# A change to a kernel

A Trainium2 kernel in raw Bass. Each change is traced through the code before it is run; then its result is given, and at the end why.

## The inputs

From the reference program:

~~~python
kernel_name = 'mk_dlrm_tower_d1_rec_r8_48d76f'
~~~

The reference program's inputs, by name, type and shape:

~~~text
dense_ctx: float32 [1024, 16]
ids: int32 [1024, 40]
tbl_0: float32 [1250, 64]
tbl_1: float32 [1250, 64]
tbl_2: float32 [1250, 64]
tbl_3: float32 [1000, 64]
tbl_4: float32 [125000, 64]
tbl_5: float32 [125000, 64]
tbl_6: float32 [1250, 64]
tbl_7: float32 [125000, 64]
tbl_8: float32 [1250, 64]
tbl_9: float32 [12500, 64]
tbl_10: float32 [12500, 64]
tbl_11: float32 [1250, 64]
tbl_12: float32 [12500, 64]
tbl_13: float32 [1000, 64]
tbl_14: float32 [12500, 64]
tbl_15: float32 [12500, 64]
tbl_16: float32 [12500, 64]
tbl_17: float32 [1000, 64]
tbl_18: float32 [12500, 64]
tbl_19: float32 [1000, 64]
tbl_20: float32 [1250, 64]
tbl_21: float32 [1000, 64]
tbl_22: float32 [1250, 64]
tbl_23: float32 [1250, 64]
tbl_24: float32 [1250, 64]
tbl_25: float32 [1250, 64]
tbl_26: float32 [1250, 64]
tbl_27: float32 [1000, 64]
tbl_28: float32 [1250, 64]
tbl_29: float32 [1250, 64]
tbl_30: float32 [1000, 64]
tbl_31: float32 [1250, 64]
tbl_32: float32 [1250, 64]
tbl_33: float32 [1250, 64]
tbl_34: float32 [1000, 64]
tbl_35: float32 [1250, 64]
tbl_36: float32 [1250, 64]
tbl_37: float32 [1000, 64]
tbl_38: float32 [1000, 64]
tbl_39: float32 [1000, 64]
W_top1: float32 [796, 512]
b_top1: float32 [512]
W_top2: float32 [512, 256]
b_top2: float32 [256]
W_top3: float32 [256, 1]
L0_rec_kernel: float32 [64, 780, 64]
~~~

## The kernel

This version passes the check below.

~~~python
from contextlib import ExitStack
import numpy as np
import concourse.bass as bass
from concourse import mybir
P = 128
FIELDS, EMBED, BATCH = 40, 64, 1024
DENSE, HID1, HID2 = 16, 512, 256
BLOCKS = FIELDS // 2
HALF = 512
HALVES = BATCH // HALF
BTILES = BATCH // P
QUAD = 4
GROUP = 16 * QUAD
CHUNK = 4
STEP_COLS = 2 * P
TABLE_ROWS = [1250, 1250, 1250, 1000, 125000, 125000, 1250, 125000, 1250, 12500, 12500, 1250, 12500, 1000,
              12500, 12500, 12500, 1000, 12500, 1000, 1250, 1000, 1250, 1250, 1250, 1250, 1250, 1000, 1250,
              1250, 1000, 1250, 1250, 1250, 1000, 1250, 1250, 1000, 1000, 1000]
HOT_BLOCKS = 2
HOT_FIELDS = 2 * HOT_BLOCKS
HOT_TILES = -(-min(TABLE_ROWS) // P)
SMALL = [f for f in range(FIELDS) if TABLE_ROWS[f] <= HOT_TILES * P][:HOT_FIELDS]
ORDER = SMALL + [f for f in range(FIELDS) if f not in SMALL]
RAW_RING, X_RING, Y_RING = 4, 2, 8
R_RING, HL_RING = 3, 2
def pair_index(i, j):
    return i * (2 * FIELDS - i - 1) // 2 + (j - i - 1)
def plan():
    steps, tiles = [], []
    for n in range(BLOCKS):
        if n % 2:
            steps.append(("diag", n, n, len(tiles)))
            tiles.append([(2 * n - 2, 2 * n - 1), (2 * n, 2 * n + 1)])
        for m in range(n):
            steps.append(("full", n, m, len(tiles)))
            tiles.append([(2 * m, 2 * n), (2 * m + 1, 2 * n)])
            tiles.append([(2 * m, 2 * n + 1), (2 * m + 1, 2 * n + 1)])
    return steps, tiles
STEPS, TILES = plan()
NSTEPS, NTILES = len(STEPS), len(TILES)
CHUNKS = NSTEPS // CHUNK
QUADS = -(-NTILES // QUAD)
GROUPS = -(-NTILES // GROUP)
DENSE_ROW = P - DENSE
SEL = 32 - 2
assert NSTEPS % CHUNK == 0
def z_row(q):
    return q // GROUP, 32 * (q % QUAD) + 2 * ((q % GROUP) // QUAD)
def sum_place(i):
    return QUAD * (i // HALVES) + QUAD + 1 + 2 * (i % HALVES)
AHEAD = 4
def turn_steps():
    first = [next((s for s, x in enumerate(STEPS) if x[1] == n), 0) for n in range(BLOCKS)]
    out = [0, 0]
    for n in range(2, BLOCKS):
        ahead = 0 if n <= 5 else 2 if n < 8 else AHEAD
        out.append(first[n] - ahead)
    return out
TURN = turn_steps()
def split_plan():
    out = [([], [], []) for _ in range(NSTEPS)]
    for n in range(HOT_BLOCKS, BLOCKS):
        first = next((s for s, q in enumerate(STEPS) if q[1] == n), 0)
        for i in range(4):
            piece = (n, i // 2, i % 2)
            s = TURN[n] + LATER + i // 2
            if n < 2:
                out[0][0].append(piece)
            elif n >= SPREAD and s < first and STEPS[s][0] == "full":
                out[s][1 + i % 2].append(piece)
            else:
                out[min(s, first) if n >= SPREAD else TURN[n]][1].append(piece)
    return out
LATER, SPREAD = 1, 8
SPLITS = split_plan()
K_POOL = 12
CALM = 36
PER_STEP = 2
def gather_plan():
    out = [[] for _ in range(NSTEPS)]
    units = [(n, t, f) for n in range(HOT_BLOCKS + RAW_RING, BLOCKS) for t in range(BTILES) for f in range(2)]
    for s in range(NSTEPS):
        while units and TURN[units[0][0] - RAW_RING] <= s and (s < CALM or len(out[s]) < PER_STEP):
            out[s].append(units.pop(0))
    assert not units
    for s, us in enumerate(out):
        assert all(s < TURN[n] or s < CALM for n, _, _ in us)
    return out
GATHERS = gather_plan()
def build(nc, dense_t, ids, hot_ids, hot_tables, tables, w1, b1, w2, b2, w3, kstream, consts, out):
    F32, F32R, I32 = mybir.dt.float32, mybir.dt.float32r, mybir.dt.int32
    ALU, ACT = mybir.AluOpType, mybir.ActivationFunctionType
    with ExitStack() as ctx:
        def sb(name, shape, dt=F32):
            return ctx.enter_context(nc.sbuf_tensor(name, shape, dt))
        def sem(name):
            return ctx.enter_context(nc.semaphore(name))
        cst = sb("cst", [P, P + SEL + 32 + HOT_TILES])
        ident = cst[:, 0:P]
        sel = cst[:, P:P + SEL + 32]
        hot_row = cst[:, P + SEL + 32:]
        idx = sb("idx", [P, BTILES, FIELDS], I32)
        raw = sb("raw", [P, RAW_RING, BTILES, P])
        emb = sb("emb", [P, BLOCKS, BATCH])
        diag_emb = sb("diag_emb", [P, BATCH])
        x = sb("x", [P, X_RING, 2, BATCH], F32R)
        k_raw = sb("k_raw", [P, R_RING, CHUNK, STEP_COLS])
        k_hi = sb("k_hi", [P, HL_RING, CHUNK, STEP_COLS], F32R)
        k_lo = sb("k_lo", [P, HL_RING, CHUNK, STEP_COLS], F32R)
        y = sb("y", [P, Y_RING, BATCH])
        with ExitStack() as early:
            def hot(name, shape, dt=F32):
                return early.enter_context(nc.sbuf_tensor(name, shape, dt))
            hot_raw = hot("hot_raw", [P, 2, HOT_TILES, EMBED])
            hot_idx = hot("hot_idx", [P, 2, BATCH], I32)
            hot_w = hot("hot_w", [P, 2, HOT_TILES, 2 * EMBED], F32R)
            onehot = hot("onehot", [P, 2, BATCH], F32R)
        z = sb("z", [P, GROUPS, BATCH])
        w3_sb = sb("w3_sb", [P, HID2 // P])
        b1_sb = sb("b1_sb", [P, HID1 // P])
        b2_sb = sb("b2_sb", [P, HID2 // P])
        out_sb = y[0:1, 0, :]
        w1_sb = raw[:, :, :, :].rearrange("p r t c -> p (r t c)")[:, 0:GROUPS * HID1].rearrange(
            "p (g n) -> p g n", g=GROUPS)
        w2_sb = emb[:, BLOCKS - 1, :].rearrange("p (k n) -> p k n", n=HID2)
        h1 = emb[:, 0:HID1 // P, :]
        h2 = emb[:, HID1 // P:HID1 // P + HID2 // P, :]
        prod = [ctx.enter_context(nc.psum_tensor(f"prod{i}", [P, BATCH], F32)) for i in range(2)]
        zsum = ctx.enter_context(nc.psum_tensor("zsum", [P, BATCH], F32))
        turned = ctx.enter_context(nc.psum_tensor("turned", [P, BATCH], F32))
        idx_in = sem("idx_in")
        const_in = sem("const_in")
        small_in = sem("small_in")
        w1_in = sem("w1_in")
        w2_in = sem("w2_in")
        gathered = [sem(f"gathered{i}") for i in range(RAW_RING)]
        hot_in = [sem(f"hot_in{i}") for i in range(2)]
        hot_hi = sem("hot_hi")
        hot_lo = sem("hot_lo")
        onehot_ready = sem("onehot_ready")
        onehot_used = sem("onehot_used")
        hot_low_saved = sem("hot_low_saved")
        hot_summed = sem("hot_summed")
        k_in = [sem(f"k_in{i}") for i in range(R_RING)]
        khi_ready = sem("khi_ready")
        klo_ready = sem("klo_ready")
        block_turned = sem("block_turned")
        emb_ready = sem("emb_ready")
        block_saved = sem("block_saved")
        xhi_ready = sem("xhi_ready")
        xlo_ready = sem("xlo_ready")
        prod_ready = sem("prod_ready")
        y_ready = sem("y_ready")
        half_summed = sem("half_summed")
        z_saved = sem("z_saved")
        h_acc = sem("h_acc")
        h_ready = sem("h_ready")
        out_done = sem("out_done")
        def steps_tiles(s):
            return STEPS[s][3] if s < NSTEPS else NTILES
        def tiles_before_block(n):
            return next((STEPS[s][3] for s in range(NSTEPS) if STEPS[s][1] >= n), NTILES)
        block = ctx.enter_context(nc.Block())
        @block.sync
        def _(sp):
            sp.dma_start(idx[:, :, :], ids.rearrange("(t p) f -> p t f", p=P)).then_inc(idx_in, 16)
            sp.dma_start(cst[:, :], consts).then_inc(const_in, 16)
            def load_hot(f):
                if f >= 2:
                    sp.wait_ge(onehot_ready, HOT_TILES * (f - 1))
                sp.dma_start(hot_raw[:, f % 2, :, :], hot_tables[f]).then_inc(hot_in[f % 2], 16)
                sp.dma_start(hot_idx[:, f % 2, :], hot_ids[f, :].partition_broadcast(P)).then_inc(hot_in[f % 2], 16)
            load_hot(0)
            load_hot(1)
            for c in range(CHUNKS):
                if c >= R_RING:
                    sp.wait_ge(klo_ready, c - R_RING + 1)
                for h in range(2):
                    sp.dma_start(k_raw[64 * h:64 * h + 64, c % R_RING, :, :],
                                 kstream[:, c, :, :]).then_inc(k_in[c % R_RING], 16)
                if c == 2:
                    for f in range(2, HOT_FIELDS):
                        load_hot(f)
                    sp.dma_start(w3_sb[:, :], w3).then_inc(small_in, 16)
                    sp.dma_start(b1_sb[:, :], b1).then_inc(small_in, 16)
                    sp.dma_start(b2_sb[:, :], b2).then_inc(small_in, 16)
            sp.wait_ge(block_turned, BLOCKS - HOT_BLOCKS)
            sp.dma_start(w1_sb, w1).then_inc(w1_in, 16)
            sp.dma_start(z[DENSE_ROW:P, GROUPS - 1, :], dense_t).then_inc(small_in, 16)
            sp.wait_ge(xlo_ready, 4 * (BLOCKS - HOT_BLOCKS))
            sp.dma_start(w2_sb, w2).then_inc(w2_in, 16)
            sp.wait_ge(h_ready, 2 * (HID1 // P + HID2 // P) + HALVES)
            sp.dma_start(out, out_sb).then_inc(out_done, 16)
            sp.wait_ge(out_done, 16)
        def split_weights(eng, c):
            eng.wait_ge(khi_ready, c + 1)
            eng.tensor_tensor(k_lo[:, c % HL_RING, :, :], k_raw[:, c % R_RING, :, :],
                              k_hi[:, c % HL_RING, :, :].bitcast(F32), ALU.subtract).then_inc(klo_ready, 1)
        def split_block(n, f, h):
            a, b = slice(64 * f, 64 * f + 64), slice(64 - 64 * f, 128 - 64 * f)
            cols = slice(HALF * h, HALF * (h + 1))
            nc.vector.wait_ge(emb_ready, n + 1)
            nc.vector.wait_ge(xhi_ready, 2 * n + f + 1)
            nc.vector.tensor_tensor(x[b, n % X_RING, f, cols], emb[a, n, cols],
                                    x[a, n % X_RING, f, cols].bitcast(F32), ALU.subtract).then_inc(xlo_ready, 1)
        @block.gpsimd
        def _(pool):
            def gather(n, t, f):
                field = ORDER[2 * n + f]
                pool.indirect_dma_start(
                    raw[:, (n - HOT_BLOCKS) % RAW_RING, t, EMBED * f:EMBED * (f + 1)], None, tables[field],
                    bass.IndirectOffsetOnAxis(ap=idx[:, t, field:field + 1], axis=0),
                ).then_inc(gathered[(n - HOT_BLOCKS) % RAW_RING], 16)
            pool.wait_ge(idx_in, 16)
            for n in range(HOT_BLOCKS, HOT_BLOCKS + RAW_RING):
                for t in range(BTILES):
                    for f in range(2):
                        gather(n, t, f)
            for s in range(NSTEPS):
                c = s // CHUNK + 1
                if s % CHUNK == 2 and max(2, K_POOL) <= c < CHUNKS:
                    split_weights(pool, c)
                for n, t, f in GATHERS[s]:
                    if (t, f) == (0, 0):
                        pool.wait_ge(block_turned, n + 1 - HOT_BLOCKS - RAW_RING)
                    gather(n, t, f)
        @block.tensor
        def _(pe):
            pe.wait_ge(const_in, 16)
            def turn(n):
                slot, turn_no = (n - HOT_BLOCKS) % RAW_RING, (n - HOT_BLOCKS) // RAW_RING
                pe.wait_ge(gathered[slot], 16 * 2 * BTILES * (turn_no + 1))
                if n:
                    pe.wait_ge(block_saved, n)
                for t in range(BTILES):
                    last = pe.transpose(turned[:, P * t:P * (t + 1)], raw[:, slot, t, :], ident)
                last.then_inc(block_turned, 1)
            def look_up(n):
                for f in range(2):
                    i = 2 * n + f
                    if f:
                        pe.wait_ge(hot_summed, n + 1)
                    elif n:
                        pe.wait_ge(block_saved, n)
                    pe.wait_ge(hot_lo, i + 1)
                    for t in range(HOT_TILES):
                        pe.wait_ge(onehot_ready, HOT_TILES * i + t + 1)
                        for h in range(HALVES):
                            cols = slice(HALF * h, HALF * (h + 1))
                            last = pe.matmul(turned[:, cols], hot_w[:, i % 2, t, :], onehot[:, t % 2, cols],
                                             start=(t == 0), stop=(t == HOT_TILES - 1))
                        last.then_inc(onehot_used, 1)
            def product(q, passes):
                if q >= 2:
                    pe.wait_ge(y_ready, q - 1)
                acc = prod[q % 2]
                for i, (w, mov) in enumerate(passes):
                    for h in range(HALVES):
                        last = pe.matmul(acc[:, HALF * h:HALF * (h + 1)], w, mov[:, HALF * h:HALF * (h + 1)],
                                         start=(i == 0), stop=(i == len(passes) - 1))
                last.then_inc(prod_ready, 1)
            def reduce_quad(k, h):
                tiles = range(QUAD * k, min(QUAD * (k + 1), NTILES))
                g, slot = QUAD * k // GROUP, (QUAD * k % GROUP) // QUAD
                if slot == 0 and g:
                    pe.wait_ge(z_saved, HALVES * (g - 1) + h + 1)
                pe.wait_ge(y_ready, tiles[-1] + 1)
                for q in tiles:
                    c = 32 * (q % QUAD)
                    last = pe.matmul(zsum[c:c + 32, HALF * h:HALF * (h + 1)],
                                     sel[:, SEL - 2 * slot:SEL - 2 * slot + 32],
                                     y[:, q % Y_RING, HALF * h:HALF * (h + 1)],
                                     start=(slot == 0), stop=(q + QUAD >= min(NTILES, GROUP * (g + 1))),
                                     tile_position=(0, c))
                last.then_inc(half_summed, 1)
            def reduce_due(q, sums):
                while sum_place(sums) == q:
                    reduce_quad(sums // HALVES, sums % HALVES)
                    sums += 1
                return sums
            look_up(0)
            look_up(1)
            sums = 0
            for s, (kind, n, m, q) in enumerate(STEPS):
                for nn in range(2, BLOCKS):
                    if TURN[nn] == s:
                        turn(nn)
                c = s // CHUNK
                if s % CHUNK == 0:
                    pe.wait_ge(klo_ready, c + 1)
                if s == 0 or STEPS[s - 1][1] != n:
                    if n < HOT_BLOCKS:
                        pe.wait_ge(xhi_ready, 2 * (n + 1))
                    else:
                        pe.wait_ge(xlo_ready, 4 * (n - HOT_BLOCKS + 1))
                hi, lo = (k[:, c % HL_RING, s % CHUNK, :] for k in (k_hi, k_lo))
                if kind == "full":
                    for f in range(2):
                        cols = slice(P * f, P * (f + 1))
                        mov = x[:, n % X_RING, f, :]
                        product(q + f, [(hi[:, cols], mov), (lo[:, cols], mov)])
                        sums = reduce_due(q + f, sums)
                else:
                    passes = []
                    for f in range(2):
                        cols = slice(P * f, P * (f + 1))
                        mov = x[:, (n - 1 + f) % X_RING, 1, :]
                        passes += [(hi[:, cols], mov), (lo[:, cols], mov)]
                    product(q, passes)
                    sums = reduce_due(q, sums)
            while sums < HALVES * QUADS:
                reduce_quad(sums // HALVES, sums % HALVES)
                sums += 1
            pe.wait_ge(small_in, 16 * 4)
            pe.wait_ge(w1_in, 16)
            pe.wait_ge(w2_in, 16)
            banks = [prod[0][:, 0:HALF], prod[0][:, HALF:], prod[1][:, 0:HALF], prod[1][:, HALF:]]
            accs = 0
            def layer(w, src, rows, h, k_tiles, out_rows, need):
                nonlocal accs
                pe.wait_ge(*need)
                if accs >= 4:
                    pe.wait_ge(h_ready, accs - 3)
                for k in range(k_tiles):
                    last = pe.matmul(banks[accs % 4][0:out_rows, :], w[:, k, rows],
                                     src[:, k, HALF * h:HALF * (h + 1)], start=(k == 0), stop=(k == k_tiles - 1))
                last.then_inc(h_acc, 1)
                accs += 1
            for h in range(HALVES):
                for m in range(HID1 // P):
                    layer(w1_sb, z, slice(P * m, P * (m + 1)), h, GROUPS, P, (z_saved, HALVES * (GROUPS - 1) + h + 1))
            for h in range(HALVES):
                for m in range(HID2 // P):
                    layer(w2_sb, h1, slice(P * m, P * (m + 1)), h, HID1 // P, P, (h_ready, HID1 // P * (h + 1)))
            w3_v = w3_sb[:, :].rearrange("p (k o) -> p k o", o=1)
            for h in range(HALVES):
                layer(w3_v, h2, slice(0, 1), h, HID2 // P, 1, (h_ready, 2 * HID1 // P + HID2 // P * (h + 1)))
        @block.scalar
        def _(act):
            def split_k(c):
                act.wait_ge(k_in[c % R_RING], 32 * (c // R_RING + 1))
                if c >= HL_RING:
                    act.wait_ge(prod_ready, steps_tiles(CHUNK * (c - HL_RING + 1)))
                act.copy(k_hi[:, c % HL_RING, :, :], k_raw[:, c % R_RING, :, :]).then_inc(khi_ready, 1)
            def save_block(n):
                act.wait_ge(block_turned, n + 1 - HOT_BLOCKS)
                if n >= X_RING:
                    act.wait_ge(prod_ready, tiles_before_block(n - 1) + (n % 2 == 0))
                act.copy(emb[:, n, :], turned[:, :]).then_inc(emb_ready, 1)
                for f in range(2):
                    rows = slice(64 * f, 64 * f + 64)
                    act.copy(x[rows, n % X_RING, f, :], turned[rows, :]).then_inc(xhi_ready, 1)
                r = slice(64 * (n % 2), 64 * (n % 2) + 64)
                if n >= 2 and n % 2 == 0:
                    act.wait_ge(y_ready, tiles_before_block(n - 1) + 1)
                act.copy(diag_emb[r, :], turned[0:64, :]).then_inc(block_saved, 1)
            def last_sum(i):
                return HALVES * (min(GROUP // QUAD * (i // HALVES + 1), QUADS) - 1) + i % HALVES
            def save_z(i):
                g, h = i // HALVES, slice(HALF * (i % HALVES), HALF * (i % HALVES + 1))
                act.wait_ge(half_summed, last_sum(i) + 1)
                rows = P if g < GROUPS - 1 else DENSE_ROW
                act.copy(z[0:rows, g, h], zsum[0:rows, h]).then_inc(z_saved, 1)
            def split_hot(f):
                act.wait_ge(hot_in[f % 2], 32 * (f // 2 + 1))
                if f >= 2:
                    act.wait_ge(onehot_used, HOT_TILES * (f - 1))
                act.copy(hot_w[:, f % 2, :, 0:EMBED], hot_raw[:, f % 2, :, :]).then_inc(hot_hi, 1)
            def save_hot(n):
                for f in range(2):
                    i = 2 * n + f
                    rows = slice(64 * f, 64 * f + 64)
                    if 1 < i + 1 < HOT_FIELDS:
                        split_hot(i + 1)
                    act.wait_ge(onehot_used, HOT_TILES * (i + 1))
                    act.copy(emb[rows, n, :], turned[64:128, :]).then_inc(hot_low_saved, 1)
                    act.copy(x[:, n % X_RING, f, :], turned[:, :]).then_inc(xhi_ready, 1)
                act.wait_ge(emb_ready, n + 1)
                act.copy(diag_emb[64 * (n % 2):64 * (n % 2) + 64, :], emb[0:64, n, :]).then_inc(block_saved, 1)
            split_hot(0)
            split_hot(1)
            save_hot(0)
            split_k(0)
            save_hot(1)
            split_k(1)
            groups = 0
            for s in range(NSTEPS):
                if s % CHUNK == 2 and s // CHUNK + 1 >= 2 and s // CHUNK + 1 < CHUNKS:
                    split_k(s // CHUNK + 1)
                for nn in range(2, BLOCKS):
                    if TURN[nn] == s:
                        save_block(nn)
                while groups < HALVES * GROUPS and sum_place(last_sum(groups)) < steps_tiles(s + 1):
                    save_z(groups)
                    groups += 1
            while groups < HALVES * GROUPS:
                save_z(groups)
                groups += 1
            banks = [prod[0][:, 0:HALF], prod[0][:, HALF:], prod[1][:, 0:HALF], prod[1][:, HALF:]]
            accs = 0
            for dst, bias, mtiles in ((h1, b1_sb, HID1 // P), (h2, b2_sb, HID2 // P)):
                for h in range(HALVES):
                    for m in range(mtiles):
                        act.wait_ge(h_acc, accs + 1)
                        act.activation(dst[:, m, HALF * h:HALF * (h + 1)], banks[accs % 4], ACT.Relu,
                                       bias=bias[:, m:m + 1]).then_inc(h_ready, 1)
                        accs += 1
            for h in range(HALVES):
                act.wait_ge(h_acc, accs + 1)
                act.copy(out_sb[:, HALF * h:HALF * (h + 1)], banks[accs % 4][0:1, :]).then_inc(h_ready, 1)
                accs += 1
        @block.vector
        def _(dve):
            def multiply(q, e):
                dve.wait_ge(prod_ready, q + 1)
                if q >= Y_RING:
                    dve.wait_ge(half_summed, HALVES * ((q - Y_RING) // QUAD + 1))
                dve.tensor_tensor(y[:, q % Y_RING, :], prod[q % 2][:, :], e, ALU.mult).then_inc(y_ready, 1)
            def add_hot(i):
                rows = slice(64 * (i % 2), 64 * (i % 2) + 64)
                dve.wait_ge(hot_low_saved, i + 1)
                dve.wait_ge(xhi_ready, i + 1)
                dve.tensor_tensor(emb[rows, i // 2, :], turned[0:64, :], emb[rows, i // 2, :],
                                  ALU.add).then_inc(emb_ready if i % 2 else hot_summed, 1)
            dve.wait_ge(const_in, 16)
            for i in range(HOT_FIELDS):
                dve.wait_ge(hot_hi, i + 1)
                dve.tensor_tensor(hot_w[:, i % 2, :, EMBED:], hot_raw[:, i % 2, :, :],
                                  hot_w[:, i % 2, :, 0:EMBED].bitcast(F32), ALU.subtract).then_inc(hot_lo, 1)
                for t in range(HOT_TILES):
                    if i and t == 2:
                        add_hot(i - 1)
                    if HOT_TILES * i + t >= 2:
                        dve.wait_ge(onehot_used, HOT_TILES * i + t - 1)
                    dve.tensor_scalar(onehot[:, t % 2, :], hot_idx[:, i % 2, :], hot_row[:, t:t + 1], None,
                                      ALU.is_equal).then_inc(onehot_ready, 1)
            add_hot(HOT_FIELDS - 1)
            split_weights(dve, 0)
            split_weights(dve, 1)
            for s, (kind, n, m, q) in enumerate(STEPS):
                c = s // CHUNK + 1
                if s % CHUNK == 2 and 2 <= c < min(K_POOL, CHUNKS):
                    split_weights(dve, c)
                for piece in SPLITS[s][1]:
                    split_block(*piece)
                if kind == "full":
                    dve.wait_ge(emb_ready, m + 1)
                    for f in range(2):
                        if f:
                            for piece in SPLITS[s][2]:
                                split_block(*piece)
                        multiply(q + f, emb[:, m, :])
                else:
                    dve.wait_ge(block_saved, n + 1)
                    multiply(q, diag_emb[:, :])
def kernel(**inputs):
    import concourse.bacc as bacc
    from concourse.bass_utils import run_bass_kernel_spmd
    a = {k: np.asarray(v) for k, v in inputs.items()}
    K = a["L0_rec_kernel"]
    kstream = np.zeros((EMBED, NSTEPS, 2, 2, EMBED), K.dtype)
    def weights(i, j):
        a, b = ORDER[i], ORDER[j]
        return K[:, pair_index(a, b)] if a < b else K[:, pair_index(b, a)].T
    for s, (kind, n, m, q) in enumerate(STEPS):
        if kind == "full":
            for f in range(2):
                for r in range(2):
                    kstream[:, s, f, r] = weights(*TILES[q + f][r])
        else:
            for f in range(2):
                kstream[:, s, f, f] = weights(*TILES[q][f])
    kstream = kstream.reshape(EMBED, CHUNKS, CHUNK, STEP_COLS)
    W1 = a["W_top1"]
    w1 = np.zeros((P, GROUPS, HID1), W1.dtype)
    for q, pairs in enumerate(TILES):
        g, row = z_row(q)
        for r in range(2):
            w1[row + r, g] = W1[pair_index(*sorted(ORDER[i] for i in pairs[r]))]
    w1[DENSE_ROW:, GROUPS - 1] = W1[-DENSE:]
    consts = np.zeros((P, P + SEL + 32 + HOT_TILES), np.float32)
    consts[:, P + SEL + 32:] = np.arange(P * HOT_TILES).reshape(P, HOT_TILES)
    hot_tables = np.zeros((HOT_FIELDS, P * HOT_TILES, EMBED), K.dtype)
    for i, f in enumerate(SMALL):
        hot_tables[i, 0:TABLE_ROWS[f]] = a[f"tbl_{f}"]
    consts[:, 0:P] = np.eye(P, dtype=np.float32)
    for r in range(2):
        consts[64 * r:64 * r + 64, P + SEL + r] = 1.0
    def chunks(w, n):
        return np.ascontiguousarray(w.reshape(n, P, -1).transpose(1, 0, 2))
    arrays = {
        "dense_t": np.ascontiguousarray(a["dense_ctx"].T),
        "ids": a["ids"],
        "hot_ids": np.ascontiguousarray(a["ids"].T[SMALL]),
        "hot_tables": hot_tables.reshape(HOT_FIELDS, P, HOT_TILES, EMBED),
        "w1": w1,
        "b1": np.ascontiguousarray(a["b_top1"].reshape(-1, P).T),
        "w2": chunks(a["W_top2"], HID1 // P),
        "b2": np.ascontiguousarray(a["b_top2"].reshape(-1, P).T),
        "w3": np.ascontiguousarray(a["W_top3"].reshape(-1, P).T),
        "kstream": kstream,
        "consts": consts,
    }
    for f in ORDER[HOT_FIELDS:]:
        arrays[f"tbl_{f}"] = a[f"tbl_{f}"]
    nc = bacc.Bacc("TRN2", target_bir_lowering=False, num_devices=1)
    h = {k: nc.dram_tensor(k, v.shape, mybir.dt.from_np(v.dtype), kind="ExternalInput").ap()
         for k, v in arrays.items()}
    out = nc.dram_tensor("out", (BATCH, 1), mybir.dt.float32, kind="ExternalOutput").ap()
    build(nc, h["dense_t"], h["ids"], h["hot_ids"], h["hot_tables"],
          {f: h[f"tbl_{f}"] for f in ORDER[HOT_FIELDS:]}, h["w1"], h["b1"], h["w2"],
          h["b2"], h["w3"], h["kstream"], h["consts"], out.rearrange("b o -> o b"))
    got = run_bass_kernel_spmd(nc, [arrays], core_ids=[0])
    return got.results[0]["out"]
~~~

## The check

Each version is built for the chip and then run in the instruction-level simulator with its race detector on. The run must end, and the outputs must be finite and agree with the reference within bounds. A version can fail by a data race, a semaphore race, a deadlock, NaN or inf, wrong values, a read of memory that it has not written, or a refusal by the build. The simulator fills memory that was never written with NaN and refuses most reads of bytes that still belong to an earlier tile.

## Change 1, to the kernel above

~~~diff
--- before.py
+++ after.py
@@ -22,7 +22,7 @@
 SMALL = [f for f in range(FIELDS) if TABLE_ROWS[f] <= HOT_TILES * P][:HOT_FIELDS]
 ORDER = SMALL + [f for f in range(FIELDS) if f not in SMALL]
 RAW_RING, X_RING, Y_RING = 4, 2, 8
-R_RING, HL_RING = 3, 2
+R_RING, HL_RING = 2, 2
 def pair_index(i, j):
     return i * (2 * FIELDS - i - 1) // 2 + (j - i - 1)
 def plan():
@@ -49,31 +49,20 @@
 def sum_place(i):
     return QUAD * (i // HALVES) + QUAD + 1 + 2 * (i % HALVES)
 AHEAD = 4
+LOW = 3
+MID = 6
 def turn_steps():
     first = [next((s for s, x in enumerate(STEPS) if x[1] == n), 0) for n in range(BLOCKS)]
     out = [0, 0]
     for n in range(2, BLOCKS):
-        ahead = 0 if n <= 5 else 2 if n < 8 else AHEAD
+        ahead = 0 if n <= LOW else 2 if n < MID else AHEAD
         out.append(first[n] - ahead)
     return out
 TURN = turn_steps()
-def split_plan():
-    out = [([], [], []) for _ in range(NSTEPS)]
-    for n in range(HOT_BLOCKS, BLOCKS):
-        first = next((s for s, q in enumerate(STEPS) if q[1] == n), 0)
-        for i in range(4):
-            piece = (n, i // 2, i % 2)
-            s = TURN[n] + LATER + i // 2
-            if n < 2:
-                out[0][0].append(piece)
-            elif n >= SPREAD and s < first and STEPS[s][0] == "full":
-                out[s][1 + i % 2].append(piece)
-            else:
-                out[min(s, first) if n >= SPREAD else TURN[n]][1].append(piece)
-    return out
-LATER, SPREAD = 1, 8
-SPLITS = split_plan()
-K_POOL = 12
+LO_LATER = 1
+LOW_AT = [min(TURN[n] + LO_LATER, next((s for s, q in enumerate(STEPS) if q[1] == n), 0)) for n in range(BLOCKS)]
+X_POOL = 5
+K_POOL = 10
 CALM = 36
 PER_STEP = 2
 def gather_plan():
@@ -104,6 +93,7 @@
         emb = sb("emb", [P, BLOCKS, BATCH])
         diag_emb = sb("diag_emb", [P, BATCH])
         x = sb("x", [P, X_RING, 2, BATCH], F32R)
+        low = sb("low", [P, BATCH], F32R)
         k_raw = sb("k_raw", [P, R_RING, CHUNK, STEP_COLS])
         k_hi = sb("k_hi", [P, HL_RING, CHUNK, STEP_COLS], F32R)
         k_lo = sb("k_lo", [P, HL_RING, CHUNK, STEP_COLS], F32R)
@@ -139,6 +129,7 @@
         hot_lo = sem("hot_lo")
         onehot_ready = sem("onehot_ready")
         onehot_used = sem("onehot_used")
+        looked = [turned, prod[0], prod[1]]
         hot_low_saved = sem("hot_low_saved")
         hot_summed = sem("hot_summed")
         k_in = [sem(f"k_in{i}") for i in range(R_RING)]
@@ -148,6 +139,8 @@
         emb_ready = sem("emb_ready")
         block_saved = sem("block_saved")
         xhi_ready = sem("xhi_ready")
+        high_ready = sem("high_ready")
+        low_ready = sem("low_ready")
         xlo_ready = sem("xlo_ready")
         prod_ready = sem("prod_ready")
         y_ready = sem("y_ready")
@@ -164,30 +157,31 @@
         @block.sync
         def _(sp):
             sp.dma_start(idx[:, :, :], ids.rearrange("(t p) f -> p t f", p=P)).then_inc(idx_in, 16)
-            sp.dma_start(cst[:, :], consts).then_inc(const_in, 16)
             def load_hot(f):
                 if f >= 2:
                     sp.wait_ge(onehot_ready, HOT_TILES * (f - 1))
                 sp.dma_start(hot_raw[:, f % 2, :, :], hot_tables[f]).then_inc(hot_in[f % 2], 16)
                 sp.dma_start(hot_idx[:, f % 2, :], hot_ids[f, :].partition_broadcast(P)).then_inc(hot_in[f % 2], 16)
             load_hot(0)
+            sp.dma_start(cst[:, :], consts).then_inc(const_in, 16)
             load_hot(1)
             for c in range(CHUNKS):
+                if c == R_RING:
+                    for f in range(2, HOT_FIELDS):
+                        load_hot(f)
                 if c >= R_RING:
                     sp.wait_ge(klo_ready, c - R_RING + 1)
                 for h in range(2):
                     sp.dma_start(k_raw[64 * h:64 * h + 64, c % R_RING, :, :],
                                  kstream[:, c, :, :]).then_inc(k_in[c % R_RING], 16)
                 if c == 2:
-                    for f in range(2, HOT_FIELDS):
-                        load_hot(f)
                     sp.dma_start(w3_sb[:, :], w3).then_inc(small_in, 16)
                     sp.dma_start(b1_sb[:, :], b1).then_inc(small_in, 16)
                     sp.dma_start(b2_sb[:, :], b2).then_inc(small_in, 16)
             sp.wait_ge(block_turned, BLOCKS - HOT_BLOCKS)
             sp.dma_start(w1_sb, w1).then_inc(w1_in, 16)
             sp.dma_start(z[DENSE_ROW:P, GROUPS - 1, :], dense_t).then_inc(small_in, 16)
-            sp.wait_ge(xlo_ready, 4 * (BLOCKS - HOT_BLOCKS))
+            sp.wait_ge(xlo_ready, 2 * (BLOCKS - HOT_BLOCKS))
             sp.dma_start(w2_sb, w2).then_inc(w2_in, 16)
             sp.wait_ge(h_ready, 2 * (HID1 // P + HID2 // P) + HALVES)
             sp.dma_start(out, out_sb).then_inc(out_done, 16)
@@ -196,13 +190,10 @@
             eng.wait_ge(khi_ready, c + 1)
             eng.tensor_tensor(k_lo[:, c % HL_RING, :, :], k_raw[:, c % R_RING, :, :],
                               k_hi[:, c % HL_RING, :, :].bitcast(F32), ALU.subtract).then_inc(klo_ready, 1)
-        def split_block(n, f, h):
-            a, b = slice(64 * f, 64 * f + 64), slice(64 - 64 * f, 128 - 64 * f)
-            cols = slice(HALF * h, HALF * (h + 1))
-            nc.vector.wait_ge(emb_ready, n + 1)
-            nc.vector.wait_ge(xhi_ready, 2 * n + f + 1)
-            nc.vector.tensor_tensor(x[b, n % X_RING, f, cols], emb[a, n, cols],
-                                    x[a, n % X_RING, f, cols].bitcast(F32), ALU.subtract).then_inc(xlo_ready, 1)
+        def split_block(eng, n):
+            eng.wait_ge(emb_ready, n + 1 - HOT_BLOCKS)
+            eng.wait_ge(high_ready, n + 1 - HOT_BLOCKS)
+            eng.tensor_tensor(low[:, :], emb[:, n, :], low[:, :].bitcast(F32), ALU.subtract).then_inc(low_ready, 1)
         @block.gpsimd
         def _(pool):
             def gather(n, t, f):
@@ -220,6 +211,9 @@
                 c = s // CHUNK + 1
                 if s % CHUNK == 2 and max(2, K_POOL) <= c < CHUNKS:
                     split_weights(pool, c)
+                for nn in range(X_POOL, BLOCKS):
+                    if TURN[nn] == s:
+                        split_block(pool, nn)
                 for n, t, f in GATHERS[s]:
                     if (t, f) == (0, 0):
                         pool.wait_ge(block_turned, n + 1 - HOT_BLOCKS - RAW_RING)
@@ -236,18 +230,15 @@
                     last = pe.transpose(turned[:, P * t:P * (t + 1)], raw[:, slot, t, :], ident)
                 last.then_inc(block_turned, 1)
             def look_up(n):
-                for f in range(2):
-                    i = 2 * n + f
-                    if f:
-                        pe.wait_ge(hot_summed, n + 1)
-                    elif n:
-                        pe.wait_ge(block_saved, n)
+                for i in range(2 * n, 2 * n + 2):
+                    if i >= len(looked):
+                        pe.wait_ge(hot_summed, i + 1 - len(looked))
                     pe.wait_ge(hot_lo, i + 1)
                     for t in range(HOT_TILES):
                         pe.wait_ge(onehot_ready, HOT_TILES * i + t + 1)
                         for h in range(HALVES):
                             cols = slice(HALF * h, HALF * (h + 1))
-                            last = pe.matmul(turned[:, cols], hot_w[:, i % 2, t, :], onehot[:, t % 2, cols],
+                            last = pe.matmul(looked[i % 3][:, cols], hot_w[:, i % 2, t, :], onehot[:, t % 2, cols],
                                              start=(t == 0), stop=(t == HOT_TILES - 1))
                         last.then_inc(onehot_used, 1)
             def product(q, passes):
@@ -280,6 +271,7 @@
                 return sums
             look_up(0)
             look_up(1)
+            pe.wait_ge(hot_summed, HOT_FIELDS - 1)
             sums = 0
             for s, (kind, n, m, q) in enumerate(STEPS):
                 for nn in range(2, BLOCKS):
@@ -292,7 +284,7 @@
                     if n < HOT_BLOCKS:
                         pe.wait_ge(xhi_ready, 2 * (n + 1))
                     else:
-                        pe.wait_ge(xlo_ready, 4 * (n - HOT_BLOCKS + 1))
+                        pe.wait_ge(xlo_ready, 2 * (n - HOT_BLOCKS + 1))
                 hi, lo = (k[:, c % HL_RING, s % CHUNK, :] for k in (k_hi, k_lo))
                 if kind == "full":
                     for f in range(2):
@@ -346,6 +338,7 @@
                 act.wait_ge(block_turned, n + 1 - HOT_BLOCKS)
                 if n >= X_RING:
                     act.wait_ge(prod_ready, tiles_before_block(n - 1) + (n % 2 == 0))
+                act.copy(low[:, :], turned[:, :]).then_inc(high_ready, 1)
                 act.copy(emb[:, n, :], turned[:, :]).then_inc(emb_ready, 1)
                 for f in range(2):
                     rows = slice(64 * f, 64 * f + 64)
@@ -354,6 +347,11 @@
                 if n >= 2 and n % 2 == 0:
                     act.wait_ge(y_ready, tiles_before_block(n - 1) + 1)
                 act.copy(diag_emb[r, :], turned[0:64, :]).then_inc(block_saved, 1)
+            def save_low(n):
+                act.wait_ge(low_ready, n + 1 - HOT_BLOCKS)
+                for f in range(2):
+                    act.copy(x[64 - 64 * f:128 - 64 * f, n % X_RING, f, :],
+                             low[64 * f:64 * f + 64, :].bitcast(F32)).then_inc(xlo_ready, 1)
             def last_sum(i):
                 return HALVES * (min(GROUP // QUAD * (i // HALVES + 1), QUADS) - 1) + i % HALVES
             def save_z(i):
@@ -373,9 +371,9 @@
                     if 1 < i + 1 < HOT_FIELDS:
                         split_hot(i + 1)
                     act.wait_ge(onehot_used, HOT_TILES * (i + 1))
-                    act.copy(emb[rows, n, :], turned[64:128, :]).then_inc(hot_low_saved, 1)
-                    act.copy(x[:, n % X_RING, f, :], turned[:, :]).then_inc(xhi_ready, 1)
-                act.wait_ge(emb_ready, n + 1)
+                    act.copy(x[:, n % X_RING, f, :], looked[i % 3][:, :]).then_inc(xhi_ready, 1)
+                    act.copy(emb[rows, n, :], looked[i % 3][64:128, :]).then_inc(hot_low_saved, 1)
+                act.wait_ge(hot_summed, 2 * n + 1)
                 act.copy(diag_emb[64 * (n % 2):64 * (n % 2) + 64, :], emb[0:64, n, :]).then_inc(block_saved, 1)
             split_hot(0)
             split_hot(1)
@@ -390,6 +388,8 @@
                 for nn in range(2, BLOCKS):
                     if TURN[nn] == s:
                         save_block(nn)
+                    if LOW_AT[nn] == s:
+                        save_low(nn)
                 while groups < HALVES * GROUPS and sum_place(last_sum(groups)) < steps_tiles(s + 1):
                     save_z(groups)
                     groups += 1
@@ -419,16 +419,15 @@
             def add_hot(i):
                 rows = slice(64 * (i % 2), 64 * (i % 2) + 64)
                 dve.wait_ge(hot_low_saved, i + 1)
-                dve.wait_ge(xhi_ready, i + 1)
-                dve.tensor_tensor(emb[rows, i // 2, :], turned[0:64, :], emb[rows, i // 2, :],
-                                  ALU.add).then_inc(emb_ready if i % 2 else hot_summed, 1)
+                dve.tensor_tensor(emb[rows, i // 2, :], looked[i % 3][0:64, :], emb[rows, i // 2, :],
+                                  ALU.add).then_inc(hot_summed, 1)
             dve.wait_ge(const_in, 16)
             for i in range(HOT_FIELDS):
                 dve.wait_ge(hot_hi, i + 1)
                 dve.tensor_tensor(hot_w[:, i % 2, :, EMBED:], hot_raw[:, i % 2, :, :],
                                   hot_w[:, i % 2, :, 0:EMBED].bitcast(F32), ALU.subtract).then_inc(hot_lo, 1)
                 for t in range(HOT_TILES):
-                    if i and t == 2:
+                    if i and t == 5:
                         add_hot(i - 1)
                     if HOT_TILES * i + t >= 2:
                         dve.wait_ge(onehot_used, HOT_TILES * i + t - 1)
@@ -441,14 +440,15 @@
                 c = s // CHUNK + 1
                 if s % CHUNK == 2 and 2 <= c < min(K_POOL, CHUNKS):
                     split_weights(dve, c)
-                for piece in SPLITS[s][1]:
-                    split_block(*piece)
+                for nn in range(HOT_BLOCKS, X_POOL):
+                    if TURN[nn] == s:
+                        split_block(dve, nn)
                 if kind == "full":
-                    dve.wait_ge(emb_ready, m + 1)
+                    if m < HOT_BLOCKS:
+                        dve.wait_ge(hot_summed, 2 * m + 2)
+                    else:
+                        dve.wait_ge(emb_ready, m + 1 - HOT_BLOCKS)
                     for f in range(2):
-                        if f:
-                            for piece in SPLITS[s][2]:
-                                split_block(*piece)
                         multiply(q + f, emb[:, m, :])
                 else:
                     dve.wait_ge(block_saved, n + 1)
~~~

### Trace

1. The diff, hunk by hunk.
- `R_RING` goes 3 to 2 (`k_raw`, `k_in`).
- `turn_steps` uses `LOW`, `MID`. `SPLITS` is removed; `LOW_AT`, `X_POOL = 5` appear; `K_POOL` goes 12 to 10.
- New SBUF `low`, list `looked = [turned, prod[0], prod[1]]`, semaphores `high_ready`, `low_ready`.
- Sync: `cst` load after `load_hot(0)`; hot fields 2 and 3 load before chunk 2; the `xlo_ready` target becomes 36.
- `split_block(eng, n)` works on `low`, on Pool for n >= 5 and DVE for 2..4.
- `look_up` rotates PSUM tensors; PE gains a `hot_summed` wait.
- ACT: `save_block` writes `low`; `save_low` is new; `save_hot` swaps its copies and waits on `hot_summed`.
- DVE: `add_hot` drops its `xhi_ready` wait, runs at t == 5 and always increments `hot_summed`; `multiply` waits are renumbered.

2. Space. `k_raw` loses 4·256·4 = 4096 bytes per partition and `low` adds 1024·4 = 4096. The sum is unchanged. `looked` names existing PSUM, so no bank is added.

3. Schedule numbers. Block n has n steps, plus one if odd: first = 0, 2, 4, 8, 12, 18, 24, 32, 40, 50 for n = 1..10. TURN is 2, 4, 6, 10, 14, 20, 28, 36, 46 for n = 2..10. LOW_AT is 2, 4, 7, 11, 15, 21, 29, 37. Each LOW_AT is before the next TURN, and at or before first[n].

4. Hot lookup, PSUM reuse. Field 0 uses `turned`, 1 `prod[0]`, 2 `prod[1]`, 3 `turned`. Field 3 waits `hot_summed >= 1`, so `add_hot(0)` is done, and that waited `hot_low_saved >= 1`. Does it also cover the `x` copy, now that the `xhi_ready` wait is gone? ACT issues the `x` copy first and the `emb` copy, carrying `hot_low_saved`, second. The Trainium skill's PSUM page calls the ScalarE queue strict FIFO, so the later copy's increment follows the earlier read. DVE's read of the same banks therefore also follows ACT's: no bank collision.

5. Release of the lookup banks. Products 0 and 1 overwrite `prod[0]` and `prod[1]`; `pe.wait_ge(hot_summed, HOT_FIELDS - 1)` needs 3, so `add_hot(1)` and `add_hot(2)` are finished. Is `turned` free of `add_hot(3)` when `turn(2)` writes it? `block_saved >= 2` comes from `save_hot(1)`, which waits only `hot_summed >= 3`, so that semaphore alone does not cover it. At s = 0, however, PE waits `klo_ready >= 1`, and `split_weights(dve, 0)` stands after `add_hot(HOT_FIELDS - 1)` on the FIFO DVE queue. `turn(2)` is at step 2, behind that wait. Closed, by an indirect line.

6. Hot progress. DVE at i = 1, t = 5 needs `hot_low_saved` 1; ACT gives it after 8 `onehot_used`, all from field 0. ACT then needs `hot_in[0]` 64: sync issues `load_hot(2)` after chunks 0 and 1 (which wait on nothing) and after `onehot_ready` 8. `save_hot(0)` waits `hot_summed` 1, from that same `add_hot(0)`. `split_hot(3)` needs `load_hot(3)`, issued after `onehot_ready` 16. `save_hot(1)` waits 3, given at i = 3, t = 5, which needs `hot_low_saved` 3 from its own first iteration. No cycle. The diagonal copy reads `emb[0:64, n]`, which is field 2n only, so 2n + 1 is the right count.

7. `low`, writer by writer. `save_block(n)` writes all of it (`high_ready`), then `emb` (`emb_ready`). `split_block` waits both at n - 1, which is 1 for n = 2, matching semaphores that now only `save_block` raises. `save_low(n)` waits `low_ready` n - 1, then copies `low[64f..]` to `x[64-64f..]`, opposite halves, as the removed `x[b]` did. May `save_block(n+1)` overwrite `low` early? ACT's own reads of `low` in `save_low(n)` raise `xlo_ready`, for which PE waits at first[n], before `turn(n+1)`, and `save_block(n+1)` waits that turn's `block_turned`; for the subtract, it follows `save_low(n)` on ACT, which already waited for it. That also orders DVE's increment 3 (n = 4) before Pool's increment 4 (n = 5), so `low_ready` has no mixed increments.

8. Operands. Pool's `tensor_tensor` takes SBUF `emb` and `low` at the same start partition, writes F32R in place over the identical pattern, and never touches PSUM. ACT's copies have one input and shift 64 partitions, at legal start partitions. `x` receives F32R outputs.

9. Consumers of `x` and `emb`. PE waits `xlo_ready` 2(n-1): two per block, issued after both high copies on ACT. Block 1 waits `xhi_ready` 4. `multiply` waits `hot_summed` 2m + 2 for m < 2, else `emb_ready` m - 1. `w2_sb` over `emb[:, 19]` waits 36 = 2·18, after Pool's last subtract; m never reaches 19.

10. Earlier turns. Block 6 turns at 14: slot 0's last reader is block 5's diagonal at step 12, covered by `tiles_before_block(5) + 1`, and its `y_ready` wait covers `diag_emb`. Block 5 at 10 writes `diag_emb` rows 64..127, last read at step 4; block 4's earlier `y_ready` wait on ACT covers that. Block 4 at step 6 needs step 4's multiply, which DVE issues before its step-6 split.

11. Chunk ring. Chunk c's load waits `klo_ready` c - 1, so both readers of chunk c - 2 are done; chunk 2 waits 1. `k_in` targets 32·(c//2 + 1) match two loads each. Can Pool's chunk 10 increment precede DVE's chunk 9? `split_k(10)` needs all products before step 36; the last needs step 34's multiplies, and DVE issues chunk 9 at the start of step 34. Ordered.

12. Pool stalls. At s = 10 Pool runs `split_block(5)`, then gathers block 9 waiting for turn(5), both served by PE step 10. At s = 46 it splits chunk 12 before `split_block(10)`; ACT also runs `split_k(12)` before `save_block(10)`. Gathers of block 13 run over 36..43, each before TURN 80, so the assertion holds. ACT's `save_low` at step 47 waits on Pool's step 46, which needs nothing later. At the end, all 18 splits and saves pair up.

13. Weighing. No fault stands. The riskiest access is `turn(2)` overwriting `turned` after `add_hot(3)`, closed by `pe.wait_ge(klo_ready, c + 1)` at step 0. The forecast is a pass.

Verdict before the run: it passes the check (chance of passing: 88 in 100).

### Result

The version passed the check.

## Why change 1 passed

A near version deadlocked:

~~~text
DeadlockException: Deadlock detected!
simulate(): machine quiescent with 17 timeline(s) still parked — deadlock:
  core 0 I-1283: parked on SemWait { wait: SyncWait { sync_type: semaphore, id: 112, ant_name: Some("hot_lo"), wait_mode: sem_ge_imm, wait_value: Some(3), wait_reg: None }, receive_overhead_ns: 12 }
  core 0 I-420: parked on SemWait { wait: SyncWait { sync_type: semaphore, id: 121, ant_name: Some("block_turned"), wait_mode: sem_ge_imm, wait_value: Some(1), wait_reg: None }, receive_overhead_ns: 8 }
[cut]
~~~

From that version to this one:

~~~diff
--- before.py
+++ after.py
@@ -167,4 +167,7 @@
             load_hot(1)
             for c in range(CHUNKS):
+                if c == R_RING:
+                    for f in range(2, HOT_FIELDS):
+                        load_hot(f)
                 if c >= R_RING:
                     sp.wait_ge(klo_ready, c - R_RING + 1)
@@ -173,6 +176,4 @@
                                  kstream[:, c, :, :]).then_inc(k_in[c % R_RING], 16)
                 if c == 2:
-                    for f in range(2, HOT_FIELDS):
-                        load_hot(f)
                     sp.dma_start(w3_sb[:, :], w3).then_inc(small_in, 16)
                     sp.dma_start(b1_sb[:, :], b1).then_inc(small_in, 16)
~~~

The easiest place to break is the sync queue at chunk 2. With `R_RING = 2`, chunk 2 first meets `sp.wait_ge(klo_ready, c - R_RING + 1)`, which asks for 1. The first `klo_ready` increment comes from `split_weights(dve, 0)`, which follows the whole hot loop and `add_hot(HOT_FIELDS - 1)` on DVE. That loop needs hot fields 2 and 3.

In the near version `load_hot(2)` and `load_hot(3)` stood under `if c == 2:`, behind that wait. Sync waited for DVE, DVE for `hot_hi` 3 from ACT's `split_hot(2)`, and ACT for `hot_in[0]` 64 from the load that sync had not issued. The message fits: `hot_lo` >= 3 is PE's wait for i = 2 in `look_up(1)`. The `block_turned` >= 1 wait is likely Pool's before block 6's gathers, a consequence. The sync, DVE and ACT waits are not among the printed lines.

Here `if c == R_RING:` issues both loads before the wait. They need only `onehot_ready` 8 and 16, which fields 0 and 1 supply. In the starting kernel `R_RING = 3` protected the old place, since chunk 2 then had no `klo_ready` wait.

The deciding rule comes from the code: a queue's wait must not stand before the load that its increment depends on. The new `low` and `looked` accesses are ordered by `low_ready`, `high_ready`, `hot_summed` and `klo_ready`, among others (`onehot_used`, `hot_low_saved`, and `xlo_ready` through `block_turned`).

On a chip. No chip run of this version is shown, and a pass in the simulator leaves that open.

The trace in hindsight. The forecast was right. Step 6 decided it: sync issues `load_hot(2)` after chunks 0 and 1, "which wait on nothing", then needs `onehot_ready` 8 and 16, so no cycle forms. Step 11 supplies the other half, that chunk 2 waits for `klo_ready` 1, but the two were not joined into the danger of the former place.

The turn steps, ring targets, the count of 36 and block 13's gathers over 36..43 all recount.

The pass settles, for the simulator, the doubt of step 5 over `turned` and the mixed-increment doubts of steps 7 and 11. Step 13 ranked `turn(2)` riskiest, while the near run broke at the hot loads. No step rested on a left-out line.

To carry over. When a load ring is shortened, recompute at which trip its reuse wait first applies, and check that every load queued behind that wait is not itself needed to produce the awaited increment.
